# A change to a kernel

A Trainium2 kernel in raw Bass. Each change is traced through the code before it is run; then its result is given, and at the end why.

## The inputs

From the reference program:

~~~python
kernel_name = 'mk_macaron_d2_jaxref_r8_97e4b3'
~~~

The reference program's inputs, by name, type and shape:

~~~text
L0_attn_x: float32 [32, 256, 128]
L0_attn_time_decay: float32 [128]
L0_attn_time_mix_k: float32 [1, 1, 128]
L0_attn_time_mix_v: float32 [1, 1, 128]
L0_attn_time_mix_r: float32 [1, 1, 128]
L0_attn_Wk: float32 [128, 128]
L0_attn_Wv: float32 [128, 128]
L0_attn_Wr: float32 [128, 128]
L0_attn_Wo: float32 [128, 128]
L0_attn_ln_g: float32 [128]
L0_attn_ln_b: float32 [128]
L0_ffn_gate_w: float32 [128, 8]
L0_ffn_w1: float32 [8, 128, 512]
L0_ffn_w2: float32 [8, 512, 128]
L1_attn_Wq: float32 [128, 128]
L1_attn_Wk: float32 [128, 128]
L1_attn_Wv: float32 [128, 128]
L1_attn_Wo: float32 [128, 128]
L1_attn_Wig: float32 [128, 4]
L1_attn_big: float32 [4]
L1_attn_Wfg: float32 [128, 4]
L1_attn_bfg: float32 [4]
L1_attn_norm_w: float32 [4, 32]
L1_attn_Wdown: float32 [128, 128]
L1_ffn_w_gate: float32 [128, 8]
L1_ffn_w_g: float32 [8, 128, 176]
L1_ffn_w_u: float32 [8, 128, 176]
L1_ffn_w_d: float32 [8, 176, 128]
~~~

## The kernel

This version passes the check below. Parts that the changes do not touch are left out, as marked.

~~~python
import itertools
import math
from contextlib import ExitStack
import concourse.bass as bass
from concourse import mybir
F32 = mybir.dt.float32
F32R = mybir.dt.float32r
U32 = mybir.dt.uint32
I32 = mybir.dt.int32
BF16 = mybir.dt.bfloat16
ACT = mybir.ActivationFunctionType
ALU = mybir.AluOpType
AX = mybir.AxisListType
P = 128
B, T, C = 32, 256, 128
TP = T // P
# ... lines 17 to 22 left out
EP = E // 2
# ... lines 24 to 26 left out
NH, DH = 4, 32
# ... lines 28 to 68 left out
class Chain:
# ... lines 70 to 73 left out
    def link(self, eng, ins, passed=None):
        self.k += 1
        ins.then_inc(self.sem, 1)
        if passed is not None:
            apart(eng, self.sem, self.base + self.b * self.per + self.k, passed)
        else:
            eng.wait_ge(self.sem, self.base + self.b * self.per + self.k)
    def end(self):
        assert self.k == self.per, (self.k, self.per)
class Memory:
    def __init__(self, nc, base):
        self.nc, self.at, self.top = nc, base, 0
    def take(self, name, shape, dtype=F32):
# ... lines 87 to 92 left out
        assert self.at <= self.nc.sbuf_usable_end, (name, self.at)
        return t
class Shared:
    def __init__(self, nc, ctx, args, out):
        self.nc, self.ctx, self.args, self.out = nc, ctx, args, out
        self.mem = Memory(nc, (nc.sbuf_base + 63) // 64 * 64)
        m = self.mem
        self.rows = m.take("X", [P, NT, ROW])
        self.X = self.rows[:, :, 0:C]
        self.ident = m.take("ident", [P, P])
# ... lines 103 to 110 left out
        self.psum = ctx.enter_context(nc.psum_tensor("banks", [P, 8, 512], F32))
        self.banks = [self.psum[:, i, :] for i in range(8)]
# ... lines 113 to 126 left out
    def constants(self, pool):
        nc = self.nc
        pool.memset(self.ident[:, :], 0.0).then_inc(self.consts, 1)
# ... lines 130 to 135 left out
        pool.affine_select(out=self.ident[:, :], in_=self.ident[:, :], compare_op=ALU.not_equal, fill=1.0,
# ... lines 137 to 139 left out
class Moments:
    def __init__(self, sh):
        mem, self.sh = sh.mem, sh
# ... lines 143 to 150 left out
        for n, kind in enumerate(LAYERS):
# ... lines 152 to 208 left out
    def rstd(self, pool, layer, k, count, b, tiles, u):
        n, ch = layer * B + b, self.chains[layer]
        sm = self.small[:, u, :, tiles]
        flat = lambda t: t[:, bass.ds(b, count), :].rearrange("p a t -> p (a t)")
# ... lines 213 to 216 left out
        pool.tensor_tensor(flat(self.nm), mean, one, ALU.mult)
        ch.link(pool, pool.tensor_scalar(sm[:, 0, :], var, 1.0, EPS_LN, ALU.mult, ALU.add))
        if LAYERS[layer] == "rwkv":
# ... lines 220 to 224 left out
            i = pool.tensor_tensor(flat(self.rs), sm[:, 1, :], sm[:, 3, :], ALU.mult)
        elif LAYERS[layer] == "mlstm":
            ch.link(pool, pool.tensor_tensor(flat(self.rs), sm[:, 0, :], half, ALU.pow))
            i = pool.tensor_tensor(flat(self.shift), flat(self.nm), flat(self.rs), ALU.mult)
        else:
            i = pool.tensor_tensor(flat(self.rs), sm[:, 0, :], half, ALU.pow)
        ch.end()
        i.then_inc(self.scaled, count)
class Normed:
    def __init__(self, sh, tag, mem, two_steps=True):
# ... lines 235 to 239 left out
        m, at = self.sh.moments, bass.ds(b - self.o, 1)
# ... lines 241 to 251 left out
    def scalar(self, act, b, u):
        act.wait_ge(self.sh.moments.scaled, self.layer * B + b + 1)
        m = self.sh.moments
        for t in range(TP):
            i = act.activation(self.xn[:, u, t, :], self.sh.X[:, TP * b + t, :], ACT.Identity,
                               scale=m.rs[:, b, t:t + 1], bias=m.shift[:, b, t:t + 1])
        i.then_inc(self.done, 1)
class Dispatch:
    NONE = 2.0
    CONSTS = 9
    def __init__(self, sh, mem, runs):
# ... lines 263 to 265 left out
        self.ones = mem.take("rt_ones", [P, P], BF16)
# ... lines 267 to 273 left out
    def constants(self, pool):
        made = self.made
        pool.memset(self.upper[:, :], 1.0).then_inc(made, 1)
        pool.memset(self.ones[:, :], 1.0).then_inc(made, 1)
        pool.memset(self.blank_row[:, :], 0.0).then_inc(made, 1)
        pool.memset(self.ones28[:, :], 1.0).then_inc(made, 1)
        pool.memset(self.sh.rows[:, :, RS + 1:], 0.0).then_inc(made, 1)
        pool.iota(self.sh.rows[:, :, META + 3].bitcast(I32), [[1, NT]], base=0, channel_multiplier=NT).then_inc(made, 1)
# ... lines 282 to 292 left out
class Top2(Layer):
# ... lines 294 to 339 left out
        self.pu, self.ph, self.py, self.px = (sh.psum[:, 0:2, :], sh.psum[:, 2:4, :]), bk[4], bk[5:7], bk[7]
# ... lines 341 to 362 left out
        part, link = place
        order = self.ORDERS[self.run]
        before = order[:order.index((r, part))]
# ... lines 366 to 387 left out
    def turn(self, pe, k):
        pe.wait_ge(self.sh.x_done, (self.layer - 1) * B + k + 1)
        need(pe, self.xT_done, self.o + k - 1)
        for t in range(TP):
            i = pe.transpose(self.pt[k % 2][:, t * P:(t + 1) * P], self.sh.X[:, TP * k + t, :], self.sh.ident[:, :])
# ... lines 393 to 418 left out
    def rank(self, pe, r):
# ... lines 420 to 425 left out
        for t in range(RT):
            after = self.onehot[:, u, t:t + 1, :].to_broadcast([P, RT - t, G])
            i = pe.matmul(out[:, t + 1:RT + 1, :], d.ones[:, :], after, start=False, stop=(t == RT - 1))
        i.then_inc(self.ranked, 1)
    def arrange_sums(self, pe):
# ... lines 431 to 433 left out
        pe.matmul(self.pplace[:, 1:2], d.ones[:, :], self.page_open[:, 0:1], start=True, stop=True).then_inc(self.arranged, 1)
# ... lines 435 to 437 left out
    def tensor(self, pe):
        sh, w, ident = self.sh, self.w, self.sh.ident
# ... lines 440 to 454 left out
        def turn_in(i, u):
# ... lines 456 to 458 left out
            pe.transpose(self.px[:, 0:P], self.xs[:, m, 0:C], ident[:, :]).then_inc(self.x_ready, 1)
# ... lines 460 to 465 left out
        def up(i, u):
# ... lines 467 to 470 left out
            for n, at in enumerate(pairs):
# ... lines 472 to 477 left out
        def turn_h(i, u):
            pe.wait_ge(self.h_done, self.count(i, u))
            need(pe, self.hlo_done, self.count(i, u, -1))
            for n, at in enumerate(self.CHUNKS):
                m = pe.transpose(self.ph[:, n * P:(n + 1) * P], self.h[:, u % 2, at:at + P], ident[:, :])
            m.then_inc(self.h_ready, 1)
        def down(i, u):
# ... lines 485 to 489 left out
            for n, (tile, at) in enumerate(((w.w[:, first:], a), (w.mixed, p), (w.w[:, first + 2 * C:], b))):
# ... lines 491 to 528 left out
    def up_lo(self, dve, first, last):
        sh, w = self.sh, self.w
        for e in range(first, last):
            dve.wait_ge(sh.weights_hi, w.ups_from() + e + 1)
            dve.tensor_tensor(w.up_lo[:, e, :], self.pw[e % 4][:, 0:self.UP], w.up_hi[:, e, :].bitcast(F32),
                              ALU.subtract).then_inc(sh.weights_lo, 1)
# ... lines 535 to 572 left out
    def link(self, dve, ins, place=None):
        self.k += 1
        ins.then_inc(self.route, 1)
        dve.wait_ge(self.route, self.k)
        assert place is None or self.k == self.mark(*place), (self.k, place)
# ... lines 578 to 585 left out
    def choose(self, dve, r):
        sh, d, RT, E8, G = self.sh, self.dispatch, self.RT, E, self.PAIRS
        link = lambda ins, place=None: self.link(dve, ins, place)
        by = lambda t: t.unsqueeze(2).to_broadcast([P, RT, E8])
        col = lambda c, r: sh.rows[:, r * RT:(r + 1) * RT, c]
# ... lines 591 to 601 left out
        link(dve.tensor_tensor(gap8, sc, by(tk(0)), ALU.subtract), (r, self.SCORES_READ))
        yield
        link(dve.scalar_tensor_tensor(out=key8, in0=gap8, scalar=0.0, in1=desc, op0=ALU.is_ge, op1=ALU.mult))
# ... lines 605 to 607 left out
        link(dve.scalar_tensor_tensor(out=gap8, in0=eq8, scalar=-BIG, in1=gap8, op0=ALU.mult, op1=ALU.add))
# ... lines 609 to 623 left out
        link(dve.scalar_tensor_tensor(out=tk(9), in0=tk(7), scalar=-13.0, in1=tk(7), op0=ALU.add, op1=ALU.mult))
        link(dve.scalar_tensor_tensor(out=tk(10), in0=tk(9), scalar=-0.5, in1=tk(8), op0=ALU.mult, op1=ALU.add))
# ... lines 626 to 640 left out
        link(dve.reciprocal(tk(14), tk(13)))
# ... lines 642 to 652 left out
    def page(self, dve, r):
        d, RT, G = self.dispatch, self.RT, self.PAIRS
        link = lambda ins, place=None: self.link(dve, ins, place)
# ... lines 656 to 667 left out
        link(dve.tensor_tensor(pg(3), nb1, nb0, ALU.subtract))
        link(dve.tensor_tensor_scan(pg(4), d.ones28[:, :], pg(3), 0.0, ALU.mult, ALU.add))
        dve.tensor_tensor(self.alloc[:, r + 1, :], self.alloc[:, r, :], pg(4)[:, G - 1:G], ALU.add)
        link(dve.tensor_tensor(pg(5), pg(4), pg(3), ALU.subtract))
        link(dve.tensor_scalar(pg(6), pg(5), self.alloc[:, r, :], float(P), ALU.add, ALU.mult))
        link(dve.tensor_tensor(pg(7), pg(6), pg(2), ALU.subtract))
        link(dve.tensor_tensor(pg(7), pg(7), d0, ALU.subtract))
        dve.tensor_tensor(pg(8), n0, d0, ALU.add)
        dve.tensor_tensor(pg(9), pg(2), d0, ALU.add)
        link(dve.scalar_tensor_tensor(out=pg(4), in0=pg(3), scalar=0.0, in1=pg(7), op0=ALU.is_gt, op1=ALU.mult))
        link(dve.tensor_tensor(d1, d0, pg(4), ALU.add))
        at, more = self.wide[:, 0, :, :], self.wide[:, 1, :, :]
# ... lines 680 to 686 left out
    def arrange(self, dve):
# ... lines 688 to 693 left out
        def link(ins):
            done[0] += 1
            ins.then_inc(self.arranged, 1)
            dve.wait_ge(self.arranged, done[0])
# ... lines 698 to 700 left out
        dve.scalar_tensor_tensor(out=free, in0=nb, scalar=float(P), in1=n, op0=ALU.mult, op1=ALU.subtract)
        link(dve.scalar_tensor_tensor(out=page, in0=d, scalar=1.0 / P, in1=nb, op0=ALU.mult, op1=ALU.add))
        link(dve.scalar_tensor_tensor(out=free, in0=page, scalar=col(0), in1=free, op0=ALU.is_equal, op1=ALU.mult))
# ... lines 704 to 709 left out
        link(dve.scalar_tensor_tensor(out=col(4), in0=cum, scalar=-1.0, in1=k, op0=ALU.mult, op1=ALU.add))
        link(dve.scalar_tensor_tensor(out=col(5), in0=col(4), scalar=-2.0, in1=k, op0=ALU.mult, op1=ALU.add))
        link(dve.scalar_tensor_tensor(out=col(5), in0=total, scalar=-1.0, in1=col(5), op0=ALU.mult, op1=ALU.add))
        link(dve.tensor_scalar(col(5), col(5), float(P), None, ALU.add))
        link(dve.tensor_tensor(col(6), col(5), col(3), ALU.mult))
        dve.tensor_scalar(self.page_place[:, :], sh.iota_tok[:, 0:P], col(4), col(6), ALU.subtract,
# ... lines 716 to 719 left out
        assert done[0] + 1 == self.ARRANGED * (self.run + 1), done
    def vector(self, dve):
# ... lines 722 to 730 left out
        assert self.k == self.begun(1) - 1, (self.k, self.begun(1))
        def xlo(i, u):
            dve.wait_ge(self.xhi_done, self.count(i, u))
            dve.tensor_tensor(self.xlo[:, u % 2, :], self.px[:, 0:P], self.xhi[:, u % 2, :].bitcast(F32),
                              ALU.subtract).then_inc(self.xlo_done, 1)
# ... lines 736 to 743 left out
        def hlo(i, u):
            dve.wait_ge(self.hhi_done, self.count(i, u))
            dve.tensor_tensor(self.hlo[:, u % 4, :], self.ph[:, 0:3 * P], self.hhi[:, u % 4, :].bitcast(F32),
                              ALU.subtract).then_inc(self.hlo_done, 1)
# ... lines 748 to 765 left out
    def centring(self, pool):
        if not self.run:
            apart(pool, *self.w.free, self.sh.passed)
            pool.tensor_scalar(self.w.centre[:, :], self.sh.ident[:, :], 1.0, -1.0 / C, ALU.mult, ALU.add).then_inc(self.w.gate_steps, 1)
    def send_rows(self, pool, r, first=0, last=RT):
# ... lines 771 to 773 left out
        for t in range(r * self.RT + first, r * self.RT + last):
            pool.indirect_dma_start(d.region[self.run], bass.IndirectOffsetOnAxis(ap=self.slot[:, t:t + 1], axis=0),
                                    self.sh.rows[:, t, :], None).then_inc(self.sent_last if r == self.EARLY else self.sent, 16)
# ... lines 777 to 800 left out
    def sync(self, sp):
# ... lines 802 to 827 left out
        rows = d.y[self.run].rearrange("(p n) c -> p n c", p=P)
        for c in range(XC):
            part = slice(c * NT // XC, (c + 1) * NT // XC)
            sp.dma_start(self.sh.X[:, part, :], rows[:, part, :]).then_inc(self.sh.x_loaded[c], 16)
# ... lines 832 to 867 left out
class Choice(Layer):
    GB = 4
    NGRP = B // GB
    GS = GB * CAP
    BH = B // 2
    def __init__(self, sh, tag, w, mem):
        self.sh, self.w, self.after = sh, w, None
# ... lines 875 to 898 left out
        end = mem.at
        mem.at = at
# ... lines 901 to 904 left out
        for h in range(2):
            if h:
                assert mem.at <= at + (end - at) // 2
                mem.at = at + (end - at) // 2
# ... lines 909 to 916 left out
        mem.at = max(end, mem.at)
        bk = sh.banks
        self.ph, self.py, self.pghi, self.pglo = bk[0:2], (bk[2], bk[7]), bk[3], bk[4]
# ... lines 920 to 1004 left out
    def turn_first(self, pe, b, u):
# ... lines 1006 to 1011 left out
        for t in range(TP):
            i = pe.transpose(self.pfirst(u)[:, t * P:(t + 1) * P], self.sh.X[:, bass.ds(TP * k + t, 1), :].rearrange("p a c -> p (a c)"),
                             self.sh.ident[:, :])
# ... lines 1015 to 1021 left out
    def score(self, pe, b, u):
        pe.wait_ge(self.xT_done, b + 1)
        bank = self.psc if self.ahead else self.pscore((b - self.o) // self.BH)
        for t in range(TP):
            o = bank[:, bass.ds((b - self.o) * TP * E + t * E, E)]
            i = pe.matmul(o, self.xT[:, u, t * P:(t + 1) * P], self.w.gate[:, :], start=True, stop=True)
        i.then_inc(self.scored, 1)
    def tensor(self, pe):
        sh, w, ident, GS = self.sh, self.w, self.sh.ident, self.GS
        def turn_choice(h):
            pe.wait_ge(self.soft, self.SOFT * (2 * self.run + h + 1))
            for t in range(TP):
                src = self.prob[:, h, t, :, :].rearrange("p b e -> p (b e)")
                i = pe.transpose(self.pprobT[h][:, t * P:(t + 1) * P], src, ident[:, :])
            i.then_inc(self.probT_ready, 1)
        def turn_slots(h):
            pe.wait_ge(self.twice_done, 2 * self.run + h + 1)
            for n in range(2):
                src = self.twice[h][:, n, :, :].rearrange("p a j -> p (a j)")
                i = pe.transpose(self.pslots[h][:, n * P:(n + 1) * P], src, ident[:, :])
            i.then_inc(self.slots_ready, 1)
        def gather(q, uq, gp, t, banks=None, free=0):
# ... lines 1044 to 1078 left out
        def turn(b, gp, bb):
# ... lines 1080 to 1082 left out
            for n in range(EP):
                i = pe.transpose(self.pback[:, n * P:(n + 1) * P], self.yT[:, gp, bb, n * P:(n + 1) * P], ident[:, :])
# ... lines 1085 to 1141 left out
    def scalar(self, act):
        GS = self.GS
        def gathered(q, gp, bb, banks=None):
# ... lines 1145 to 1163 left out
        def yev(g, gp, e):
# ... lines 1165 to 1168 left out
            src = self.py[e % 2][:, 0:GS].rearrange("p (b j) -> p b j", b=self.GB)
            act.activation(self.yT[:, gp, :, e * CAP:(e + 1) * CAP], src, ACT.Copy).then_inc(self.yev_done, 1)
# ... lines 1171 to 1218 left out
    def vector(self, dve):
        sh, X = self.sh, self.sh.X
        def softmax(h):
            before = self.SOFT * (2 * self.run + h)
            def link(i, k):
                i.then_inc(self.soft, 1)
                dve.wait_ge(self.soft, before + k)
# ... lines 1226 to 1233 left out
            link(dve.tensor_tensor(logit, score, by(self.max), ALU.subtract), 2)
            link(dve.tensor_tensor(logit, logit, rs.unsqueeze(2).to_broadcast([P, NT // 2, E]), ALU.mult), 4)
            link(dve.tensor_reduce(self.sum[:, h, :], logit, AX.X, ALU.add), 5)
            link(dve.reciprocal(self.max[:, h, :], self.sum[:, h, :]), 6)
# ... lines 1238 to 1263 left out
        def slots(h):
            dve.wait_ge(self.slots_ready, 2 * self.run + h + 1)
            for n, dst in enumerate((self.slot_token, self.slot_weight)):
                src = self.pslots[h][:, n * P:(n + 1) * P].rearrange("p (b n a) -> p b n a", n=EP, a=2)
                for a in range(2):
                    i = dve.tensor_copy(dst[a * CAP:(a + 1) * CAP, h * self.BH:(h + 1) * self.BH, :],
                                        src[a * CAP:(a + 1) * CAP, :, :, a])
            i.then_inc(self.slots_done, 1)
        def xlo(q, uq):
            dve.wait_ge(self.xhi_done, q + 1)
            dve.tensor_tensor(self.xlo[:, uq, :, :], self.norm.xn[:, uq, :, :], self.xhi[:, uq, :, :].bitcast(F32),
                              ALU.subtract).then_inc(self.xlo_done, 1)
# ... lines 1276 to 1281 left out
        def hlo(g, e):
            n = E * g + e
            for c in range(2):
                dve.wait_ge(self.hhi_done, 2 * n + c + 1)
                k = slice(2 * c, 2 * c + 2)
                flat = lambda t: t[:, e % 2, k, :].rearrange("p c s -> p (c s)")
                dve.tensor_tensor(flat(self.hlo), self.h[:, c, :], flat(self.hhi).bitcast(F32),
                                  ALU.subtract).then_inc(self.hlo_done, 1)
        def ylo(b, ub):
            dve.wait_ge(self.yhi_done, b + 1)
            yw = self.yw[:, ub, :].rearrange("p (n c) -> p n c", c=C)
            dve.tensor_tensor(self.yhl[:, ub, :, 1, :], yw, self.yhl[:, ub, :, 0, :].bitcast(F32), ALU.subtract).then_inc(self.ylo_done, 1)
# ... lines 1294 to 1343 left out
        assert rounds == E
# ... lines 1345 to 1418 left out
class ChoiceWeights:
# ... lines 1420 to 1431 left out
    def centring(self, pool):
        pool.wait_ge(self.sh.consts, self.sh.N_CONSTS)
        pool.tensor_scalar(self.centre[:, :], self.sh.ident[:, :], 1.0, -1.0 / C, ALU.mult, ALU.add).then_inc(self.gate_steps, 1)
    def centre_gate(self, pe, bank):
        pe.wait_ge(self.gate_in, 16)
        pe.wait_ge(self.gate_steps, 1)
        pe.matmul(bank[:, 0:E], self.centre[:, :], self.gate_raw[:, :], start=True, stop=True).then_inc(self.gate_steps, 1)
        pe.wait_ge(self.gate_steps, 3)
    def keep_gate(self, act, bank):
        act.wait_ge(self.gate_steps, 2)
        act.activation(self.gate[:, :], bank[:, 0:E], ACT.Copy).then_inc(self.gate_steps, 1)
    def sync(self, sp):
        self.split.sync(sp)
class Rwkv(Layer):
# ... lines 1446 to 1455 left out
        self.before = f("w_before", [P, 3, C])
# ... lines 1457 to 1492 left out
    def tensor_parts(self, pe):
        sh, ident = self.sh, self.sh.ident
        def turn(b, u):
# ... lines 1496 to 1499 left out
            for t in range(TP):
                i = pe.transpose(self.px[:, t * P:(t + 1) * P], self.norm.xn[:, u, t, :], ident[:, :])
            i.then_inc(self.xT_ready, 1)
        def project(b, u):
# ... lines 1504 to 1506 left out
            for n, (o, done) in enumerate(((self.pkv[u][:, 0:T], None), (self.pkv[u][:, T:2 * T], self.kv_done),
# ... lines 1508 to 1533 left out
    def early_scalar(self, act, n):
        x1, step = self.scalar_parts(act)
        if n == 0:
            act.wait_ge(self.w_in, 32)
            act.preload_act_table_set("natural_log_exp_and_others")
# ... lines 1539 to 1547 left out
    def scalar_parts(self, act):
        def x1(b, u):
            act.wait_ge(self.xT_ready, b + 1)
            need(act, self.r_done, b - 1)
            act.activation(self.x1[:, u, 1:T + 1], self.px[:, 0:T], ACT.Identity, scale=self.cols[:, 4:5],
                           bias=self.cols[:, 5:6]).then_inc(self.x1_done, 1)
# ... lines 1554 to 1560 left out
        def inverse(b, u):
            act.wait_ge(self.under_done, b + 1)
            need(act, self.z_done, b - 1)
            act.activation(self.over[:, u, :], self.under[:, u, :], ACT.Ln, scale=-1.0).then_inc(self.ln_done, 1)
# ... lines 1565 to 1616 left out
            dve.wait_ge(self.out_done, b + 1)
            x = X[:, bass.ds(TP * b, TP), :]
            dve.tensor_tensor(x, x, self.po[u][:, 0:TP * C].rearrange("p (t c) -> p t c", t=TP), ALU.add).then_inc(sh.x_done, 1)
        def step(s, u):
            if inside(s):
                scan_num(s, u)
                divisor(s, u)
            if inside(s - 1):
                first_quotient(s - 1, 1 - u)
            if inside(s - 2):
                update(s - 2, u)
            if inside(s - 1):
                quotient(s - 1, 1 - u)
            sh.moments.stats_of(dve, self.layer + 1, s - 2, u)
            sh.moments.gather_of(dve, self.layer + 1, s - 2, u)
        step(0, 0)
        self.steps(dve, step)
    def early_gpsimd(self, pool, n, free):
        norm, step = self.gpsimd_parts(pool)
        if n == 0:
            apart(pool, *free, self.sh.passed)
            norm(0, 0)
        if n == 2:
            norm(1, 1)
        if n == 4:
            norm(2, 0)
    def gpsimd(self, pool):
        _, step = self.gpsimd_parts(pool)
        self.steps(pool, step)
    def gpsimd_parts(self, pool):
        def er1(b, u):
            apart(pool, self.under_done, b - 1, self.sh.passed)
            apart(pool, self.er_done, b + 1, self.sh.passed)
            pool.tensor_scalar(self.er1[:, u, :], self.er[:, u, :], -1.0, -1.0, ALU.mult, ALU.add).then_inc(self.er1_done, 1)
        def norm(b, u):
            self.norm.gpsimd(pool, b, u, lambda: apart(pool, self.xT_ready, b - 1, self.sh.passed))
        def step(s, u):
            if isinstance(s, int) and s == 1:
                er1(0, 0)
                er1(1, 1)
                norm(3, 1)
                self.sh.moments.scale(pool, self.layer, B - 1, 1)
                return
            if inside(s + 2):
                norm(s + 2, u)
            if inside(s):
                er1(s, u)
            self.scale_next(pool, s - 3, 1 - u)
        return norm, step
class Mlstm(Layer):
# ... lines 1667 to 1673 stand in the diff
        self.norm = Normed(sh, tag, mem, two_steps=False)
        f = lambda n, s, d=F32: mem.take(f"{tag}_{n}", s, d)
        self.xT = f("xT", [P, B, T])
        self.dead_end = mem.at
        sh.moments.shift = f("norm_shift", [P, B, TP])
        self.wq, self.wk, self.wd0, self.wd = f("wq", [P, C]), f("wk", [P, C]), f("wdown_in", [P, C]), f("wdown", [P, C + E])
        self.wdT = f("wdown_turned", [P, C])
        self.score = f("gate_scores", [P, NT, E])
        self.rstd_inverse = f("rstd_inverse", [P, NT])
        self.wvo = f("wvo", [P, 2 * C])
        self.wgate = f("wgate", [P, 2 * NH + E])
        self.bias = f("gate_bias", [P, 2 * NH])
        self.nw = f("norm_w", [P, 1])
        self.ones = f("ones", [P, 1])
        self.aT = f("aT", [P, TP, B * NH])
        self.emT = f("emT", [P, TP, B * NH])
        at = mem.at
# ... lines 1691 to 1714 stand in the diff
        self.w_in, self.setup = sh.layer_in, sh.layer_setup
        self.xT_ready, self.xT_done, self.scored = s("xT_ready"), s("xT_done"), s("scored")
        self.gates, self.table_done = s("gate_steps"), s("gate_tables_done")
        self.rows_ready, self.rows = s("rows_ready"), s("row_steps")
        self.run_stored, self.cols_ready, self.cols_done = s("run_stored"), s("cols_ready"), s("cols_done")
        self.row_in = sh.row_in
        self.qk_ready, self.vo_ready, self.qk_done, self.vo_done = s("qk_ready"), s("vo_ready"), s("qk_done"), s("vo_done")
        self.s_done, self.d_done, self.masked, self.ct_done = s("s_done"), s("d_done"), s("d_masked"), s("ct_done")
        self.av_done, self.avc_done = s("av_done"), s("avc_done")
        self.head = Chain(s("head_steps"), 5)
        self.hsum, self.mean_done = s("head_sum_done"), s("head_mean_done")
        self.cen_done, self.sq_done, self.var_done = s("cen_done"), s("sq_done"), s("var_done")
        self.rstd = Chain(s("head_rstd_steps"), 2)
        self.hn_done, self.hg_done, self.hT_ready, self.hT_done, self.out_done = (
            s("hn_done"), s("hg_done"), s("hT_ready"), s("hT_done"), s("out_done"))
        self.run_dram = sh.nc.dram_tensor(f"{tag}_run", [B, NH * T], F32).ap()
    def steps(self, step):
        for s in range(B + 5):
            step(s, s % 2)
    LOADS = ("ml_wq", "ml_wk", "ml_wvo", "ml_wdown", "ml_wgate", "ml_norm_w")
    WEIGHTS_IN = 16 * (len(LOADS) + 1 + Rwkv.LOADED)
    def load_weights(self, sp):
        a = self.sh.args
        for dst, n in zip((self.wq, self.wk, self.wvo, self.wd0, self.wgate[:, 0:2 * NH], self.nw), self.LOADS):
            sp.dma_start(dst[:, :], a[n]).then_inc(self.w_in, 16)
        sp.dma_start(self.bias[:, :], a["ml_bias"].to_broadcast([P, 2 * NH])).then_inc(self.w_in, 16)
    def sync(self, sp):
        sp.wait_ge(self.rows, 4)
# ... lines 1743 to 1749 stand in the diff
            sp.dma_start(dst, self.run_dram[bass.ds(b, 1), :].to_broadcast([P, NH * T])).then_inc(self.row_in[u], 16)
        pipeline(sp, row, 0, B - 1, 2, B - 3)
    def tensor(self, pe):
        sh, ident = self.sh, self.sh.ident
        def turn_first(b, u):
            pe.wait_ge(self.norm.done, b + 1)
            need(pe, self.xT_done, b - 1)
            for t in range(TP):
                i = pe.transpose(self.ps[u][:, t * P:(t + 1) * P], self.norm.xn[:, u, t, :], ident[:, :])
            i.then_inc(self.xT_ready, 1)
        def score(b, u):
            if inside(b + 1):
                turn_first(b + 1, 1 - u)
            pe.wait_ge(self.xT_done, b + 1)
            for t in range(TP):
# ... lines 1765 to 1786 stand in the diff
            pe.matmul(self.pq[:, 0:T], self.wq[:, :], self.xT[:, b, :], start=True, stop=True)
            pe.matmul(self.pq[:, T:2 * T], self.wk[:, :], self.xT[:, b, :], start=True, stop=True).then_inc(self.qk_ready, 1)
        def project_vo(b):
            need(pe, self.vo_done, b)
            for t in range(TP):
                i = pe.matmul(self.pvo[:, t * 2 * C:(t + 1) * 2 * C], self.xT[:, b, t * P:(t + 1) * P], self.wvo[:, :],
                              start=True, stop=True)
            i.then_inc(self.vo_ready, 1)
        def scores(b, u):
            pe.wait_ge(self.qk_done, b + 1)
            need(pe, self.ct_done, NH * b)
            rows = [slice(DH * h, DH * h + DH) for h in range(NH)]
            for h, k in enumerate(rows):
                pe.matmul(self.ps[h][:, 0:T], self.ks[k, u, 0:P], self.qs[k, u, :], start=True, stop=True)
            for h, k in enumerate(rows):
                pe.matmul(self.ps[h][:, T:T + P], self.ks[k, u, P:T], self.qs[k, u, P:T], start=True,
                          stop=True).then_inc(self.s_done, 1)
        def attend(b, u, h):
            if h == 0:
                need(pe, self.avc_done, b)
                pe.wait_ge(self.vo_done, b + 1)
            pe.wait_ge(self.ct_done, NH * b + h + 1)
            o = [self.pav[:, (t * NH + h) * (DH + 1):(t * NH + h + 1) * (DH + 1)] for t in range(TP)]
            c = self.ct[:, u, h, :]
            pe.matmul(o[0], c[:, 0:P], self.vx[:, u, 0, h, :], start=True, stop=True)
            pe.matmul(o[1], c[:, P:T], self.vx[:, u, 0, h, :], start=True, stop=False)
            i = pe.matmul(o[1], c[:, T:T + P], self.vx[:, u, 1, h, :], start=False, stop=True)
            if h == NH - 1:
                i.then_inc(self.av_done, 1)
        def turn_back(b, u):
            pe.wait_ge(self.hg_done, b + 1)
            need(pe, sh.x_done, self.x0 + b)
            for t in range(TP):
                i = pe.transpose(self.pm[:, t * P:(t + 1) * P], self.hg[:, u, t, :], ident[:, :])
            i.then_inc(self.hT_ready, 1)
        def out(b, u):
            pe.wait_ge(self.hT_done, b + 1)
            for t in range(TP):
                i = pe.matmul(self.pm[:, t * (C + E):(t + 1) * (C + E)], self.hT[:, u, t * P:(t + 1) * P], self.wd[:, :],
                              start=True, stop=True)
            i.then_inc(self.out_done, 1)
        def step(s, u):
            if inside(s):
                scores(s, u)
            if inside(s - 4):
                out(s - 4, u)
            if inside(s + 1):
                project_qk(s + 1)
                project_vo(s + 1)
            if inside(s):
                for h in range(NH):
                    attend(s, u, h)
            if s == B:
                self.after.rank(pe, 0)
            if inside(s - 3):
                turn_back(s - 3, 1 - u)
            if s == B + 1:
                self.after.rank(pe, 1)
            if s == B + 3:
                self.after.rank(pe, 2)
        pe.wait_ge(sh.consts, sh.N_CONSTS)
        turn_first(0, 0)
        pe.wait_ge(self.w_in, self.WEIGHTS_IN)
# ... lines 1850 to 1861 stand in the diff
            act.wait_ge(self.xT_ready, b + 1)
            act.activation(self.xT[:, b, :], self.ps[u][:, 0:T], ACT.Copy).then_inc(self.xT_done, 1)
        def qk(b, u):
            act.wait_ge(self.qk_ready, b + 1)
            need(act, self.s_done, NH * (b - 1))
            act.activation(self.qs[:, u, :], self.pq[:, 0:T], ACT.Copy, scale=float(DH) ** -0.5)
            act.activation(self.ks[:, u, :], self.pq[:, T:2 * T], ACT.Copy).then_inc(self.qk_done, 1)
        def vo(b, u):
            act.wait_ge(self.vo_ready, b + 1)
            need(act, self.av_done, b - 1)
            need(act, self.hg_done, b - self.THR + 1)
            src = self.pvo[:, :].rearrange("p (t n) -> p t n", t=TP)
            act.activation(self.vx[:, u, :, :, 0:DH], src[:, :, 0:C].rearrange("p t (h d) -> p t h d", h=NH), ACT.Copy)
            act.activation(self.th[:, b % self.THR, :, :], src[:, :, C:2 * C], ACT.Tanh, scale=0.5).then_inc(self.vo_done, 1)
        def decay(b, u):
            act.wait_ge(self.row_in[u], self.ROWS_BEFORE + 8 * (b - u) + 16)
            need(act, self.ct_done, NH * (b - 1))
            for h in range(NH):
                n = NH * b + h
                act.activation(self.logd[:, u, h, 0:T], self.run_row[:, u, h, :], ACT.Exp, bias=self.aT[:, 0, n:n + 1])
                i = act.activation(self.logd[:, u, h, T:], self.run_row[:, u, h, P:T], ACT.Exp, bias=self.aT[:, 1, n:n + 1])
            i.then_inc(self.d_done, 1)
        def avc(b, u):
            act.wait_ge(self.av_done, b + 1)
            need(act, self.head.sem, 5 * (b - 1))
            n = TP * NH * (DH + 1)
            act.activation(self.av[:, u, :, :].rearrange("p a d -> p (a d)"), self.pav[:, 0:n], ACT.Copy).then_inc(self.avc_done, 1)
        def square(b, u):
            act.wait_ge(self.cen_done, b + 1)
            need(act, self.var_done, b - 1)
            act.activation(self.sq[:, u, :, :], self.d[:, u, :, :], ACT.Square).then_inc(self.sq_done, 1)
        def hT(b, u):
            act.wait_ge(self.hT_ready, b + 1)
            need(act, self.out_done, b - 1)
            act.activation(self.hT[:, u, :], self.pm[:, 0:T], ACT.Copy).then_inc(self.hT_done, 1)
        def step(s, u):
            if inside(s + 1):
                qk(s + 1, 1 - u)
                vo(s + 1, 1 - u)
            if inside(s + 2):
                decay(s + 2, u)
            for r, first in enumerate(self.ROUTED):
                if s == first + 5:
                    self.after.gate_exp(act, r)
            if inside(s - 3):
                hT(s - 3, 1 - u)
            if inside(s - 1):
                square(s - 1, 1 - u)
            if inside(s):
                avc(s, u)
            if s == B + 1:
                self.after.gate_exp(act, 2)
        self.norm.scalar(act, 0, 0)
        self.norm.scalar(act, 1, 1)
        for b in range(B):
            xT(b, b % 2)
            if inside(b + 2):
# ... lines 1919 to 1940 stand in the diff
            k = [0]
            def link(ins):
                k[0] += 1
                ins.then_inc(self.gates, 1)
                dve.wait_ge(self.gates, k[0])
            dve.wait_ge(self.scored, B)
            wide = self.bias[:, :].unsqueeze(1).to_broadcast([P, NT, 2 * NH])
            first = sh.psum[:, 4:6, :].rearrange("p t (b g) -> p (t b) g", g=self.FIRST)
            link(dve.tensor_tensor(self.raw[:, :, :], first[:, :, 0:2 * NH], wide, ALU.add))
            for t in range(TP):
                by_row = lambda x: x.rearrange("p (b t) e -> p b t e", t=TP)[:, :, t, :]
                inverse = self.rstd_inverse[:, :].rearrange("p (b t) -> p b t", t=TP)[:, :, t]
                dve.tensor_tensor(by_row(self.score[:, :, :]), first[:, t * B:(t + 1) * B, 2 * NH:],
                                  inverse.unsqueeze(2).to_broadcast([P, B, E]), ALU.mult)
            dve.wait_ge(self.table_done, 1)
            by = lambda t: t[:, :, :].rearrange("p t (b h) -> p (t b) h", h=NH)
# ... lines 1957 to 1978 stand in the diff
            def link(ins):
                k[0] += 1
                ins.then_inc(self.rows, 1)
# ... lines 1982 to 1998 stand in the diff
            for h in range(NH):
                dve.wait_ge(self.s_done, NH * b + h + 1)
                dve.tensor_tensor(self.ct[:, u, h, :], self.ps[h][:, 0:self.TRI], self.logd[:, u, h, :],
                                  ALU.mult).then_inc(self.ct_done, 1)
        def heads(b, u):
            ch, n8 = self.head, self.n8
            ch.begin(b)
            dve.wait_ge(self.avc_done, b + 1)
            total = self.av[:, u, :, DH]
            wide = lambda t: t.unsqueeze(2).to_broadcast([P, TP * NH, DH])
            by = lambda t: t[:, u, :, :].rearrange("p t (h d) -> p (t h) d", d=DH)
            ch.link(dve, dve.scalar_tensor_tensor(out=n8[:, u, 0, :], in0=total, scalar=-1.0, in1=total, op0=ALU.mult, op1=ALU.max))
            em = self.emT[:, :, bass.ds(NH * b, NH)]
            two = lambda t: t.rearrange("p (t h) -> p t h", t=TP)
            ch.link(dve, dve.tensor_tensor(two(n8[:, u, 1, :]), two(n8[:, u, 0, :]), em, ALU.max))
            ch.link(dve, dve.tensor_scalar(n8[:, u, 0, :], n8[:, u, 1, :], EPS_HEAD, None, ALU.add))
            ch.link(dve, dve.reciprocal(n8[:, u, 1, :], n8[:, u, 0, :]))
            need(dve, self.cen_done, b - 1)
            ch.link(dve, dve.tensor_tensor(by(self.hv), self.av[:, u, :, 0:DH], wide(n8[:, u, 1, :]), ALU.mult))
            ch.end()
            dve.tensor_reduce(n8[:, u, 2, :], by(self.hv), AX.X, ALU.add).then_inc(self.hsum, 1)
        def variance(b, u):
            dve.wait_ge(self.sq_done, b + 1)
            dve.tensor_reduce(self.n8[:, u, 3, :], self.sq[:, u, :, :].rearrange("p t (h d) -> p (t h) d", d=DH),
                              AX.X, ALU.add).then_inc(self.var_done, 1)
        def gate_out(b, u):
            dve.wait_ge(self.hn_done, b + 1)
            need(dve, self.hT_ready, b - 1)
            flat = lambda t: t[:, u, :, :].rearrange("p t c -> p (t c)")
            dve.scalar_tensor_tensor(out=flat(self.hg), in0=self.th[:, b % self.THR, :, :].rearrange("p t c -> p (t c)"), scalar=1.0, in1=flat(self.hn), op0=ALU.add,
                                     op1=ALU.mult).then_inc(self.hg_done, 1)
        def update(b):
            dve.wait_ge(self.out_done, b + 1)
            x, score = X[:, TP * b:TP * b + TP, :], self.score[:, TP * b:TP * b + TP, :]
            out = self.pm[:, 0:TP * (C + E)].rearrange("p (t c) -> p t c", t=TP)
            dve.tensor_tensor(score, score, out[:, :, C:], ALU.add)
            dve.tensor_tensor(x, x, out[:, :, 0:C], ALU.add).then_inc(sh.x_done, 1)
        def step(s, u):
            if inside(s):
                weights(s, u)
            if inside(s - 4):
                update(s - 4)
            if inside(s - 3):
                gate_out(s - 3, 1 - u)
            if inside(s - 1):
                heads(s - 1, 1 - u)
            if inside(s - 2):
                variance(s - 2, u)
            if inside(s - 4):
                self.moments_next(dve, s - 4, u)
            if s == self.ROUTED[0] - 1:
                self.after.first_counts(dve)
            for r, first in enumerate(self.ROUTED):
                if s == first:
                    self.choosing = self.after.choose(dve, r)
                if first <= s < first + self.after.CHUNKED:
                    next(self.choosing, None)
            if s == B:
                self.after.page(dve, 0)
            if s == B + 1:
                self.after.page(dve, 1)
                self.after.choose_whole(dve, 2)
            if s == B + 3:
                self.after.page(dve, 2)
        def gate_weights(b):
            if b == 0:
                dve.wait_ge(self.w_in, self.WEIGHTS_IN)
                dve.tensor_copy(self.wgate[:, 2 * NH:], self.after.w.gate[:, :]).then_inc(self.setup, 1)
        dve.wait_ge(sh.consts, sh.N_CONSTS)
# ... lines 2068 to 2073 stand in the diff
        gate_math()
        row_math()
        self.steps(step)
    def gpsimd(self, pool):
        sh = self.sh
        def causal(b, u):
            apart(pool, self.d_done, b + 1, sh.passed)
            for at in (0, T):
                d = self.logd[:, u, :, at:at + P]
                i = pool.affine_select(out=d, in_=d, compare_op=ALU.is_ge, fill=0.0, base=0, pattern=[[0, NH], [1, P]],
                                       channel_multiplier=-1)
            i.then_inc(self.masked, 1)
        by = lambda t, u: t[:, u, :, :].rearrange("p t (h d) -> p (t h) d", d=DH)
        wide = lambda t: t.unsqueeze(2).to_broadcast([P, TP * NH, DH])
        def centre(b, u):
            n8 = self.n8
            apart(pool, self.hsum, b + 1, sh.passed)
            apart(pool, self.hn_done, b - 1, sh.passed)
            pool.tensor_scalar(n8[:, u, 4, :], n8[:, u, 2, :], -1.0 / DH, 0.0, ALU.mult, ALU.add).then_inc(self.mean_done, 1)
            pool.wait_ge(self.mean_done, b + 1)
            pool.tensor_tensor(by(self.d, u), by(self.hv, u), wide(n8[:, u, 4, :]), ALU.add).then_inc(self.cen_done, 1)
        def scale(b, u):
            n8, ch = self.n8, self.rstd
            ch.begin(b)
            apart(pool, self.var_done, b + 1, sh.passed)
            ch.link(pool, pool.tensor_scalar(n8[:, u, 4, :], n8[:, u, 3, :], 1.0 / DH, EPS_HEAD, ALU.mult, ALU.add))
            ch.link(pool, pool.tensor_tensor(n8[:, u, 5, :], n8[:, u, 4, :], sh.mhalf[:, 0:TP * NH], ALU.pow))
            ch.end()
            need(pool, self.hg_done, b - 1)
            pool.tensor_tensor(by(self.hn, u), by(self.d, u), wide(n8[:, u, 5, :]), ALU.mult).then_inc(self.hn_done, 1)
        def step(s, u):
            if inside(s + 1):
                causal(s + 1, 1 - u)
            if inside(s - 1):
                centre(s - 1, 1 - u)
            if inside(s - 2):
                scale(s - 2, u)
            if inside(s - 5):
                self.scale_next(pool, s - 5, 1 - u)
            if s == B:
                self.after.send_rows(pool, 0)
            if s == B + 1:
                self.after.send_rows(pool, 1, 0, 8)
            if s == B + 2:
                self.after.send_rows(pool, 1, 8)
        sh.start(pool, self.x0)
        causal(0, 0)
        self.steps(step)
class Split:
    def __init__(self, sh, tag, parts, stage_mem, loads=0, splits=0, pieces=1, places=None, free=None):
        self.sh, self.parts, self.loads, self.splits = sh, parts, loads, splits
# ... lines 2125 to 2152 left out
    def rest_piece(self, eng, i):
        hi, lo, st = self.piece(i)
        eng.wait_ge(self.hi, self.splits + i + 1)
        eng.tensor_tensor(lo, st, hi.bitcast(F32), ALU.subtract).then_inc(self.lo, 1)
# ... lines 2157 to 2170 left out
def build(nc, args, out):
    with ExitStack() as ctx:
        sh = Shared(nc, ctx, args, out)
        mem = sh.mem
# ... lines 2175 to 2180 left out
        for n, kind in enumerate(LAYERS):
# ... lines 2182 to 2189 left out
            elif kind == "top2":
# ... lines 2191 to 2199 left out
                assert layer.big <= before.dead_end and mem.at <= before.dead_end
                half = before.gathered_at + 4 * E * C
                assert half + 4 * E * C <= before.stage_at
                w.split = Split(sh, "t2", w.parts, mem, len(choice_w.parts) + 1, choice_w.split.steps,
                                places=(before.gathered_at, half, before.hidden_at), free=(None, None, w.idle))
                assert mem.at <= before.hidden_end
# ... lines 2206 to 2208 left out
            elif kind == "mlstm":
# ... lines 2210 to 2212 left out
                assert first["top2"].big <= layer.dead_end
# ... lines 2214 to 2307 left out
~~~

## The check

Each version is built for the chip and then run in the instruction-level simulator with its race detector on. The run must end, and the outputs must be finite and agree with the reference within bounds. A version can fail by a data race, a semaphore race, a deadlock, NaN or inf, wrong values, a read of memory that it has not written, or a refusal by the build. The simulator fills memory that was never written with NaN and refuses most reads of bytes that still belong to an earlier tile.

## Change 1, to the kernel above

~~~diff
--- before.py
+++ after.py
@@ -1667,7 +1667,6 @@
     TRI = T + P
     ROUTED = 12, 22
     ROWS_BEFORE = 8 * B * LAYERS.count("choice")
-    SERIES = 8
     THR = 5
     def __init__(self, sh, tag, mem):
         self.sh, self.after = sh, None
@@ -1691,24 +1690,24 @@
         g = lambda n, s, d=F32: mem.take(f"{tag}_g_{n}", s, d)
         self.raw = g("raw", [P, NT, 2 * NH])
         self.cap = g("capped", [P, NT, 2 * NH])
-        self.g_ig, self.g_fg, self.g_abs, self.g_e, self.g_s, self.g_s2, self.g_acc, self.g_acc2, self.g_lf, self.g_neg = (
-            g(n, [P, TP, B * NH]) for n in ("ig", "fg", "abs", "e", "s", "s2", "acc", "acc2", "lf", "neg"))
+        self.g_ig, self.g_fg, self.g_abs, self.g_e, self.g_ln, self.g_lf, self.g_neg = (
+            g(n, [P, TP, B * NH]) for n in ("ig", "fg", "abs", "e", "ln", "lf", "neg"))
         self.r_cum, self.r_a, self.r_run, self.r_negrun, self.r_m, self.r_em = (
             g("row_" + n, [P, T]) for n in ("cum", "a", "run", "negrun", "m", "em"))
         end = mem.at
         mem.at = at
+        self.ct = f("weights", [P, 2, NH, self.TRI])
+        self.hv, self.d, self.sq, self.hn, self.hg = (f(n, [P, 2, TP, C]) for n in ("hv", "d", "sq", "hn", "hg"))
+        assert end <= mem.at
         self.run_row = f("run_row", [P, 2, NH, T])
         self.qs = f("q", [P, 2, T])
         self.ks = f("k", [P, 2, T])
         self.vx = f("v", [P, 2, TP, NH, DH + 1])
         self.th = f("o_tanh", [P, self.THR, TP, C])
         self.logd = f("log_decay", [P, 2, NH, self.TRI])
-        self.ct = f("weights", [P, 2, NH, self.TRI])
         self.av = f("av", [P, 2, TP * NH, DH + 1])
         self.n8 = f("n8", [P, 2, 6, TP * NH])
-        self.hv, self.d, self.sq, self.hn, self.hg = (f(n, [P, 2, TP, C]) for n in ("hv", "d", "sq", "hn", "hg"))
         self.hT = f("hT", [P, 2, T])
-        mem.at = max(end, mem.at)
         bk = sh.banks
         self.ps, self.pq, self.pvo, self.pav, self.pm = bk[0:4], bk[4], bk[5], bk[6], bk[7]
         s = lambda n: sh.sem(f"{tag}_{n}")
@@ -1743,7 +1742,6 @@
         dst = self.run_dram.rearrange("b (h t) -> (b h) t", h=NH)
         sp.dma_start(dst, self.r_negrun[:, :]).then_inc(self.run_stored, 16)
         sp.wait_ge(self.run_stored, 16)
-        sp.wait_ge(self.cols_done, 1)
         def row(b, u):
             need(sp, self.d_done, b - 1)
             dst = self.run_row[:, u, :, :].rearrange("p h t -> p (h t)")
@@ -1765,22 +1763,21 @@
                 o = self.sh.banks[4 + t][:, b * self.FIRST:(b + 1) * self.FIRST]
                 i = pe.matmul(o, self.xT[:, b, t * P:(t + 1) * P], self.wgate[:, :], start=True, stop=True)
             i.then_inc(self.scored, 1)
-        def fold_gate():
+        def turn_down():
             pe.wait_ge(self.setup, 2 + Rwkv.SETUP)
             pe.transpose(self.pav[:, 0:C], self.wd[:, 0:C], ident[:, :]).then_inc(self.setup, 1)
+        def fold_gate():
             pe.wait_ge(self.setup, 4 + Rwkv.SETUP)
             pe.matmul(self.pav[:, C:C + E], self.wdT[:, :], self.wgate[:, 2 * NH:], start=True, stop=True).then_inc(self.setup, 1)
         def turn_gates():
             pe.wait_ge(self.gates, self.GATE_STEPS)
             for n, src in enumerate((self.g_lf, self.g_ig)):
                 for t in range(TP):
-                    i = pe.transpose(self.pvo[:, (TP * n + t) * P:(TP * n + t + 1) * P], src[:, t, :], ident[:, :])
+                    i = pe.transpose(self.pm[:, (TP * n + t) * P:(TP * n + t + 1) * P], src[:, t, :], ident[:, :])
             i.then_inc(self.rows_ready, 1)
-            pe.wait_ge(self.rows, 3)
-            pe.wait_ge(self.table_done, 3)
-            for n, src in enumerate((self.r_a, self.r_em)):
-                for t in range(TP):
-                    i = pe.transpose(self.pav[:, (TP * n + t) * P:(TP * n + t + 1) * P], src[:, t * P:(t + 1) * P], ident[:, :])
+        def turn_row(bank, src):
+            for t in range(TP):
+                i = pe.transpose(bank[:, t * P:(t + 1) * P], src[:, t * P:(t + 1) * P], ident[:, :])
             i.then_inc(self.cols_ready, 1)
         def project_qk(b):
             need(pe, self.qk_done, b)
@@ -1850,12 +1847,17 @@
         pe.wait_ge(self.setup, 1 + Rwkv.SETUP)
         for b in range(B):
             score(b, b % 2)
+        turn_down()
+        pe.wait_ge(self.gates, self.BANKS_READ)
+        project_qk(0)
+        turn_gates()
         fold_gate()
-        turn_gates()
+        project_vo(0)
         pe.wait_ge(self.setup, 6 + Rwkv.SETUP)
-        pe.wait_ge(self.cols_done, 1)
-        project_qk(0)
-        project_vo(0)
+        pe.wait_ge(self.rows, 2)
+        turn_row(self.pav, self.r_a)
+        pe.wait_ge(self.table_done, 4)
+        turn_row(self.pm, self.r_em)
         self.steps(step)
     def scalar(self, act):
         def xT(b, u):
@@ -1919,22 +1921,27 @@
                 self.norm.scalar(act, b + 2, b % 2)
         act.wait_ge(self.gates, 1)
         act.activation(self.cap[:, :, :], self.raw[:, :, :], ACT.Tanh, scale=1.0 / CAPG).then_inc(self.table_done, 1)
+        act.preload_act_table_set("natural_log_exp_and_others")
         act.wait_ge(self.gates, 4)
         act.activation(self.g_e[:, :, :], self.g_abs[:, :, :], ACT.Exp, scale=-1.0).then_inc(self.table_done, 1)
+        act.wait_ge(self.table_done, 2)
+        act.activation(self.g_ln[:, :, :], self.g_e[:, :, :], ACT.Ln, bias=self.ones[:, 0:1]).then_inc(self.table_done, 1)
+        act.preload_act_table_set("exp_and_others")
         act.wait_ge(self.setup, 3 + Rwkv.SETUP)
         act.activation(self.wdT[:, :], self.pav[:, 0:C], ACT.Copy).then_inc(self.setup, 1)
+        qk(0, 0)
         act.wait_ge(self.setup, 5 + Rwkv.SETUP)
         act.activation(self.wd[:, C:], self.pav[:, C:C + E], ACT.Copy).then_inc(self.setup, 1)
+        vo(0, 0)
         act.wait_ge(self.rows, 5)
         act.activation(self.r_em[:, :], self.r_m[:, :], ACT.Exp, scale=-1.0).then_inc(self.table_done, 1)
         act.wait_ge(self.cols_done, 1)
-        qk(0, 0)
-        vo(0, 0)
         decay(0, 0)
         decay(1, 1)
         self.steps(step)
     FIRST = 2 * NH + E
-    GATE_STEPS = 1 + 3 + 4 + SERIES + 1 + 1
+    BANKS_READ = 1 + 1
+    GATE_STEPS = 1 + 3 + 1
     def vector(self, dve):
         sh, X = self.sh, self.sh.X
         def gate_math():
@@ -1957,22 +1964,11 @@
             link(dve.tensor_scalar(by(self.g_ig), self.cap[:, :, 0:NH], CAPG, None, ALU.mult))
             link(dve.tensor_scalar(by(self.g_fg), self.cap[:, :, NH:2 * NH], CAPG, None, ALU.mult))
             flat = lambda t: t[:, :, :].rearrange("p t n -> p (t n)")
-            fg, e, s, s2, acc, acc2 = (flat(t) for t in (self.g_fg, self.g_e, self.g_s, self.g_s2, self.g_acc, self.g_acc2))
+            fg = flat(self.g_fg)
             link(dve.scalar_tensor_tensor(out=flat(self.g_abs), in0=fg, scalar=-1.0, in1=fg, op0=ALU.mult, op1=ALU.max))
-            dve.wait_ge(self.table_done, 2)
-            dve.tensor_scalar(flat(self.g_neg), fg, 0.0, None, ALU.min)
-            link(dve.tensor_scalar(acc, e, 2.0, None, ALU.add))
-            link(dve.reciprocal(acc2, acc))
-            link(dve.tensor_tensor(s, e, acc2, ALU.mult))
-            link(dve.tensor_tensor(s2, s, s, ALU.mult))
-            n = self.SERIES
-            a, b = acc, acc2
-            link(dve.tensor_scalar(a, s2, 1.0 / (2 * n + 1), None, ALU.mult))
-            for j in range(n - 1, 0, -1):
-                link(dve.scalar_tensor_tensor(out=b, in0=a, scalar=1.0 / (2 * j + 1), in1=s2, op0=ALU.add, op1=ALU.mult))
-                a, b = b, a
-            link(dve.scalar_tensor_tensor(out=b, in0=a, scalar=1.0, in1=s, op0=ALU.add, op1=ALU.mult))
-            link(dve.scalar_tensor_tensor(out=flat(self.g_lf), in0=b, scalar=-2.0, in1=flat(self.g_neg), op0=ALU.mult, op1=ALU.add))
+            dve.wait_ge(self.table_done, 3)
+            link(dve.scalar_tensor_tensor(out=flat(self.g_lf), in0=fg, scalar=0.0, in1=flat(self.g_ln), op0=ALU.min,
+                                          op1=ALU.subtract))
             assert k[0] == self.GATE_STEPS, k
         def row_math():
             k = [0]
@@ -1982,17 +1978,17 @@
                 dve.wait_ge(self.rows, k[0])
             dve.wait_ge(self.rows_ready, 1)
             ones = self.ones[:, 0:1].to_broadcast([P, T])
-            link(dve.tensor_tensor_scan(self.r_cum[:, :], ones, self.pvo[:, 0:T], 0.0, ALU.mult, ALU.add))
-            link(dve.tensor_tensor(self.r_a[:, :], self.pvo[:, T:2 * T], self.r_cum[:, :], ALU.subtract))
+            link(dve.tensor_tensor_scan(self.r_cum[:, :], ones, self.pm[:, 0:T], 0.0, ALU.mult, ALU.add))
+            link(dve.tensor_tensor(self.r_a[:, :], self.pm[:, T:2 * T], self.r_cum[:, :], ALU.subtract))
             link(dve.tensor_tensor_scan(self.r_run[:, :], self.r_a[:, :], self.r_a[:, :], -3.0e38, ALU.max, ALU.max))
             link(dve.tensor_scalar(self.r_negrun[:, :], self.r_run[:, :], -1.0, None, ALU.mult))
             link(dve.tensor_tensor(self.r_m[:, :], self.r_cum[:, :], self.r_run[:, :], ALU.add))
             dve.wait_ge(self.cols_ready, 1)
             flat = lambda t: t[:, :, :].rearrange("p t n -> p (t n)")
-            dve.tensor_copy(flat(self.aT), self.pav[:, 0:T])
-            dve.tensor_copy(flat(self.emT), self.pav[:, T:2 * T])
-            dve.wait_ge(self.run_stored, 16)
-            dve.memset(self.vx[:, :, :, :, DH:DH + 1], 1.0).then_inc(self.cols_done, 1)
+            dve.tensor_copy(flat(self.aT), self.pav[:, 0:T]).then_inc(self.cols_done, 1)
+            dve.wait_ge(self.cols_ready, 2)
+            dve.tensor_copy(flat(self.emT), self.pm[:, 0:T]).then_inc(self.cols_done, 1)
+            dve.wait_ge(self.cols_done, 2)
         def weights(b, u):
             dve.wait_ge(self.masked, b + 1)
             need(dve, self.av_done, b - 1)
@@ -2068,6 +2064,7 @@
         for c in range(XC):
             sh.moments.moments_loaded(dve, self.layer, c, gate_weights)
         dve.memset(self.ones[:, :], 1.0)
+        dve.memset(self.vx[:, :, :, :, DH:DH + 1], 1.0)
         dve.tensor_scalar(self.wd[:, 0:C], self.wd0[:, :], self.nw[:, 0:1], 0.5, ALU.mult, ALU.mult).then_inc(self.setup, 1)
         dve.wait_ge(sh.moments.scaled, self.layer * B + B)
         dve.reciprocal(self.rstd_inverse[:, :], sh.moments.rs[:, :, :].rearrange("p b t -> p (b t)"))
~~~

### Trace

1. The hunks in order.
- `SERIES` is dropped.
- The gate scratch becomes seven buffers (`ln` is new). `ct` and `hv, d, sq, hn, hg` now overlay the scratch, and `run_row`, `qs`, `ks`, `vx`, `th`, `logd` and the rest move behind them. An assert replaces the `max`.
- SP loses its wait on `cols_done`.
- PE splits off `turn_down`, moves the gate transposes from bank 5 to bank 7 (`pm`), and adds `turn_row`. It also issues `project_qk(0)` earlier.
- ACT gains `Ln`, two table preloads, and earlier `qk(0,0)` and `vo(0,0)`.
- `BANKS_READ` is 2 and `GATE_STEPS` is 5.
- DVE replaces the series by one op, splits the column copies, and moves the `vx` memset to the layer's start.

2. Space, with NT = 64, B*NH = 128 and T = 256. `raw` and `cap` take 2048 B each, the seven `g_` buffers 7168 and the six `r_` buffers 6144, so `end` is at+17408. `ct` is 2*4*384*4 = 12288 and the five others are 2048 each, giving at+22528. `assert end <= mem.at` holds. The body's total is the same list of tensors, and it already exceeded the old 20480 of scratch, so the layer's top does not move.

3. Which late write lands on which scratch?
- `ct` u=0 covers 0–6143: `raw`, `cap`, `g_ig`, `g_fg`. u=1 covers 6144–12287: `abs`, `e`, `ln`, `lf`, `neg`, `r_cum`.
- `hv` is on `r_a` and `r_run`.
- `d` is on `r_negrun` (u=0) and `r_m` (u=1).
- `sq` u=0 is on `r_em`.

4. Can `ct` overwrite something still being read? PE reads `g_lf` and `g_ig` in `turn_gates`, and DVE has done `dve.wait_ge(self.rows_ready, 1)`. ACT's reads of `raw`, `g_abs` and `g_e` end with table_done 1, 2 and 3, and DVE waits for 1 and 3. `hv` over `r_a`: PE's read ends with cols_ready 1, awaited by DVE. All ordered.

5. Does `d` u=0 race with the store of `r_negrun`, now that DVE's `run_stored` wait is gone? SP waits `run_stored` for 16 before any row load. ACT's `decay(0,0)` waits on `row_in`, and Pool's `causal` waits on `d_done` 1 before `centre(0,0)`. The full 16 means the store is finished, as the Trainium skill's DMA page says. `d` u=1 over `r_m`: the Exp that reads it gives table_done 4, then PE's cols_ready 2, then DVE, then `hsum` to Pool. `sq` u=0 over `r_em`: PE's transposes give cols_ready 2, which DVE awaits, and `cen_done` carries it to ACT.

6. SP's removed `cols_done` wait: it guarded `run_row` against the old overlay. `run_row` now starts at at+22528, past all scratch, so the loads for b = 0 and 1 may run while `row_math` is still going.

7. Is the early `vx` memset safe? `vx` sits at at+34816, clear of the scratch. It follows `moments_loaded`, beside the memset of `ones`. ACT fills columns 0:DH; the memset covers DH for both u, so PE finds every column written. PE's `attend` waits `ct_done`, from a much later instruction on DVE's strict FIFO with its own waits between. The branch of `build` that places this layer is left out; the layer's extent is unchanged.

8. `ones` is now ACT's bias. It is written by DVE before all of `gate_math`, and ACT has passed `gates` 4, with DVE's linked waits in between. Shape [P,1] fp32 is a legal per-partition bias.

9. Count `gates`: raw 1, ig 2, fg 3, abs 4, lf 5. `GATE_STEPS` = 5 agrees. The two score reads of banks 4 and 5 carry no increment; can `project_qk(0)` hit bank 4 under them? PE waits for 2, given by `g_ig`, which DVE issues after both and after `table_done`. DVE starts it only behind those in its strict FIFO, so its completion increment follows their reads. `project_vo(0)` into bank 5 comes later still.

10. Bank 6. The `wd` transpose writes columns 0–127 and ACT's `wdT` copy gives setup 4. `fold_gate` waits for 4 and writes 128 onward; ACT's copy gives 6. PE waits for 6 before `turn_row(self.pav, self.r_a)`. `attend(0)` then waits `ct_done` 1, behind DVE's `aT` copy. No overlap of two engines remains.

11. Bank 7. The gate transposes fill 0–511. DVE reads the halves in links 1 and 2; PE waits `rows` 2, then `table_done` 4, before rewriting 0–255. The `emT` copy follows cols_ready 2, and the next writer, `turn_back`, needs `hg_done`, far later in DVE's stream. In `r_a` only one input is PSUM, which the skill's PSUM page requires.

12. Deadlock run.
- PE: setup 2 to 3, gates 2, qk, gates 5, rows_ready, setup 4 to 5, vo, setup 6, rows 2, cols_ready 1, table 4, cols_ready 2.
- ACT: gates 1, table 1, gates 4, tables 2 and 3, setup 3 to 4, qk, setup 5 to 6, vo, rows 5, table 4, cols_done 1, decay.
- DVE: table 1, table 3, gates 5, rows_ready, rows 1–5, cols_ready 1, cols_done 1, cols_ready 2, cols_done 2.

Could ACT's qk block something PE needs first? PE issues qk before needing gates 5, and table 3 precedes ACT's qk. Could DVE's rows 5 need ACT's vo? No; ACT's vo needs only PE's `project_vo(0)`, issued before the setup 6 wait. The order has no cycle.

13. Semaphore races: `table_done` has ACT alone, `cols_ready` PE alone, `cols_done` DVE alone, with ordered thresholds. ACT's cols_done 1 covers `aT`, which is all `decay` reads; `emT` is read by DVE after its own wait for 2.

14. Values: min(f,0) − ln(1 + exp(−|f|)) is log-sigmoid. The op computes `(fg min 0.0) subtract g_ln`, in the right order. ln's argument lies in (1, 2], so it is finite. `g_neg` is neither written nor read now. The skill's ScalarE page puts exp and ln in `natural_log_exp_and_others`, and tanh with exp in `exp_and_others`, with copies in every set. Ln's error bound is not given there; an fp32-sized error in the gate sum should be mild.

15. Early step 0: `scores(0)` uses banks 0–3 after `qk_done` 1, which ACT issues behind all `xT` copies. `project_qk(1)` needs `qk_done` 1, `project_vo(1)` needs `vo_done` 1. Both come from the prologue.

16. Nothing followed to a failure. The riskiest new access is Pool's write of `d` over `r_negrun`, closed by `sp.wait_ge(self.run_stored, 16)` through `row_in` and `d_done`. Next is PE's early write of bank 4, closed by `pe.wait_ge(self.gates, self.BANKS_READ)`. Residual doubt lies in left-out placement lines and Ln accuracy. The forecast is a pass.

Verdict before the run: it passes the check (chance of passing: 84 in 100).

### Result

The version passed the check. It also gave the right result on a Trainium2 chip.

## Why change 1 passed

A near version failed with a data race:

~~~text
PsumBankConflict: PSUM bank conflict (core 0): PE WRITE(banks) and the earlier DVE READ(banks) both use PSUM bank 6, partitions 0-31, and nothing orders them: the earlier instruction is DVE instruction #2679 and engine PE is only synchronized with DVE instructions through #2678.
Prior Instruction I-34142 : DVE TensorCopy wait:S[mlstm_cols_ready]>=1 out=[dt.float32@mlstm_aT_178_set:[[256, 128], [1, 256]]] in=[dt.float32@banks_set+3072:[[4096, 128], [1, 256]]]  update:S[mlstm_cols_done]++1
[cut]
~~~

From that version to this one:

~~~diff
--- before.py
+++ after.py
@@ -1776,7 +1776,7 @@
                     i = pe.transpose(self.pm[:, (TP * n + t) * P:(TP * n + t + 1) * P], src[:, t, :], ident[:, :])
             i.then_inc(self.rows_ready, 1)
-        def turn_row(n, src):
+        def turn_row(bank, src):
             for t in range(TP):
-                i = pe.transpose(self.pav[:, (TP * n + t) * P:(TP * n + t + 1) * P], src[:, t * P:(t + 1) * P], ident[:, :])
+                i = pe.transpose(bank[:, t * P:(t + 1) * P], src[:, t * P:(t + 1) * P], ident[:, :])
             i.then_inc(self.cols_ready, 1)
         def project_qk(b):
@@ -1856,7 +1856,7 @@
         pe.wait_ge(self.setup, 6 + Rwkv.SETUP)
         pe.wait_ge(self.rows, 2)
-        turn_row(0, self.r_a)
+        turn_row(self.pav, self.r_a)
         pe.wait_ge(self.table_done, 4)
-        turn_row(1, self.r_em)
+        turn_row(self.pm, self.r_em)
         self.steps(step)
     def scalar(self, act):
@@ -1988,5 +1988,5 @@
             dve.tensor_copy(flat(self.aT), self.pav[:, 0:T]).then_inc(self.cols_done, 1)
             dve.wait_ge(self.cols_ready, 2)
-            dve.tensor_copy(flat(self.emT), self.pav[:, T:2 * T]).then_inc(self.cols_done, 1)
+            dve.tensor_copy(flat(self.emT), self.pm[:, 0:T]).then_inc(self.cols_done, 1)
             dve.wait_ge(self.cols_done, 2)
         def weights(b, u):
~~~

The weakest place was the second `turn_row`. Before it PE waits only `pe.wait_ge(self.table_done, 4)`. That count comes from ACT's Exp of `r_m`, which waits `rows` 5. DVE issues the `aT` copy after that step, so nothing tells PE that the copy has finished.

`turn_row(self.pm, self.r_em)` keeps it right: the copy reads bank 6 while PE writes bank 7. Bank 7 is free by then, because DVE's last reads of it end at `rows` 2 and PE has executed `pe.wait_ge(self.rows, 2)`. Bank 6 is next written by `attend`, after `ct_done` 1, which DVE gives later than `dve.wait_ge(self.cols_done, 2)`.

The near version put both tables in `self.pav`, at columns 0–255 and 256–511. Its message names the DVE TensorCopy into `aT` from bank 6 (#2679) and says PE is synchronized only through #2678, likely the `r_m` step. The PE write is likely a `turn_row(1, self.r_em)` transpose.

The deciding rule, from the Trainium skill's PSUM page and matched by the message, is that two engines need ordering per bank and quadrant, even on disjoint columns. The near version on a chip: not run.

The trace in hindsight. Steps 10 and 11 decided it: step 10 places `aT` in bank 6 and the next bank 6 write behind its copy; step 11 closes bank 7 with `rows` 2 and `table_done` 4. Step 16 names other accesses as the riskiest and passes over this pair.

Step 13 is false in "`aT`, which is all `decay` reads": `decay` also reads `self.run_row`, guarded by its `row_in` wait.

The recounted sizes hold: 17408, 22528 and 34816, with `BANKS_READ` 2 and `GATE_STEPS` 5. Step 7 rested partly on left-out placement lines; both passes show no fault from them. Step 14 left Ln accuracy open; the chip's right result settles it for the inputs run.

To carry over. When one PSUM staging copy is split into two produce-and-copy rounds, check that the second TensorE write either waits for the first round's copy or uses another bank or another quadrant, since disjoint columns of one bank and quadrant still collide.
